# A change to a kernel

A Trainium2 kernel in raw Bass. Each change is traced through the code before it is run; then its result is given, and at the end why.

## The inputs

From the reference program:

~~~python
kernel_name = 'mk_recurrent_d1_jaxref_r4_b219f5'
_drawn_inputs = setup_inputs
def setup_inputs(seed: int=0):
    np.random.seed(seed)
    _w = jnp.asarray
    def _L0_attn_setup():
        import jax, jax.numpy as jnp
        import numpy as np
        BASE_THETA = 0.5
        K_DOP = 0.2
        K_NOR = 0.15
        K_SERO = 0.1
        DIM = 256
        key = jax.random.key(seed)
        ks = jax.random.split(key, 9)
        scale = 1.0 / np.sqrt(DIM)
        x = jax.random.normal(ks[0], (2, 512, DIM), dtype=jnp.float32)
        Wq = jax.random.normal(ks[1], (DIM, DIM), dtype=jnp.float32) * scale
        bq = jnp.zeros((DIM,), dtype=jnp.float32)
        Wk = jax.random.normal(ks[2], (DIM, DIM), dtype=jnp.float32) * scale
        bk = jnp.zeros((DIM,), dtype=jnp.float32)
        Wv = jax.random.normal(ks[3], (DIM, DIM), dtype=jnp.float32) * scale
        bv = jnp.zeros((DIM,), dtype=jnp.float32)
        Wo = jax.random.normal(ks[4], (DIM, DIM), dtype=jnp.float32) * scale
        bo = jnp.zeros((DIM,), dtype=jnp.float32)
        return {'x': x, 'Wq': Wq, 'bq': bq, 'Wk': Wk, 'bk': bk, 'Wv': Wv, 'bv': bv, 'Wo': Wo, 'bo': bo}
    _L0_attn_in = _L0_attn_setup()
    def _L0_ffn_setup():
        import jax, jax.numpy as jnp
        import numpy as np
        TOP_K = 2
        key = jax.random.key(seed)
        k1, k2, k3 = jax.random.split(key, 3)
        B, S, H, E = (4, 512, 256, 8)
        x = jax.random.normal(k1, (B, S, H), dtype=jnp.float32)
        gate_w = jax.random.normal(k2, (E, H), dtype=jnp.float32) / np.sqrt(H)
        gate_b = jnp.zeros((E,), dtype=jnp.float32)
        expert_w = jax.random.normal(k3, (E, H, H), dtype=jnp.float32) / np.sqrt(H)
        expert_b = jnp.zeros((E, H), dtype=jnp.float32)
        return {'x': x, 'gate_w': gate_w, 'gate_b': gate_b, 'expert_w': expert_w, 'expert_b': expert_b}
    _L0_ffn_in = _L0_ffn_setup()
    _d = {'L0_attn_x': _L0_attn_in['x'], 'L0_attn_Wq': _L0_attn_in['Wq'], 'L0_attn_bq': _L0_attn_in['bq'], 'L0_attn_Wk': _L0_attn_in['Wk'], 'L0_attn_bk': _L0_attn_in['bk'], 'L0_attn_Wv': _L0_attn_in['Wv'], 'L0_attn_bv': _L0_attn_in['bv'], 'L0_attn_Wo': _L0_attn_in['Wo'], 'L0_attn_bo': _L0_attn_in['bo'], 'L0_ffn_gate_w': _L0_ffn_in['gate_w'], 'L0_ffn_gate_b': _L0_ffn_in['gate_b'], 'L0_ffn_expert_w': _L0_ffn_in['expert_w'], 'L0_ffn_expert_b': _L0_ffn_in['expert_b']}
    _x0 = _d['L0_attn_x']
    _d['L0_attn_x'] = jax.random.normal(jax.random.fold_in(jax.random.key(seed), 1), (1, 4096, 256), dtype=_x0.dtype)
    del _x0
    return _d
def setup_inputs(seed=0):
    import zlib
    import numpy as np
    out = dict(_drawn_inputs(seed))
    spreads = {'L0_attn_bq': (0.0, 0.8),
     'L0_attn_bk': (0.0, 0.8),
     'L0_attn_bv': (0.0, 0.342),
     'L0_attn_bo': (0.0, 0.342),
     'L0_ffn_gate_b': (0.0, 0.8),
     'L0_ffn_expert_b': (0.0, 0.8)}
    factors = {}
    for name, (base, spread) in spreads.items():
        noise = np.random.default_rng([zlib.crc32(name.encode()), seed]).standard_normal(out[name].shape)
        drawn = base * np.exp(spread * noise) if base else spread * noise
        out[name] = jnp.asarray(drawn.astype(out[name].dtype))
    for name, factor in factors.items():
        out[name] = (out[name] * factor).astype(out[name].dtype)
    return out
~~~

## The kernel

This version passes the check below. Parts that the changes do not touch are left out, as marked.

~~~python
from contextlib import ExitStack
import concourse.bass as bass
from concourse import mybir
F32 = mybir.dt.float32
F32R = mybir.dt.float32r
I32 = mybir.dt.int32
U32 = mybir.dt.uint32
ALU = mybir.AluOpType
ACT = mybir.ActivationFunctionType
AX = mybir.AxisListType
P = 128
S = 4096
D = 256
KD = D // P
E = 8
NT = S // P
GT = 2
NG = NT // GT
GW = GT * P
BANK = 512
NE = E * D // BANK
GC = E + 2
CH = 1024
CPT = S // CH
CPB = 2 * CPT
NB = NT // 2
HPC = CH // BANK
EXP_LAG = 5
T_LAG = 6
EPS = 1e-5
RSQRT_MAGIC = float(0x5F3759DF)
def after(engine, semaphore, count):
    if not isinstance(count, int) or count > 0:
        engine.wait_ge(semaphore, count)
def after_both(engine, semaphore, count, done, done_count):
    if not isinstance(count, int):
        count = engine.to_reg(count)
    engine.wait_ge(done, done_count)
    engine.wait_ge(semaphore, count)
def there(index, end):
    return not isinstance(index, int) or 0 <= index < end
class Steps:
    def __init__(self, engine, semaphore):
        self.engine, self.semaphore, self.base, self.n = engine, semaphore, 0, 0
# ... lines 45 to 47 left out
    def wait(self):
        self.engine.wait_ge(self.semaphore, self.base + self.n)
# ... lines 50 to 54 left out
def build(nc, x, wq, wk, wv, wo_t, cols, gate_t, gate_b, expert_t, expert_b, bo, out):
# ... lines 56 to 58 left out
    with ctx:
        def sb(name, shape, dt=F32, where=ctx, side="left"):
            return where.enter_context(nc.sbuf_tensor(name, shape, dt, side=side))
        def ps(name, shape, where):
            return where.enter_context(nc.psum_tensor(name, shape, F32))
        def sem(name):
            return ctx.enter_context(nc.semaphore(name))
# ... lines 66 to 74 left out
        g_sb = sb("g_sb", [P, 2, GT, D])
        r_ready, t_ready, hi_done, lo_done = map(sem, ("r_ready", "t_ready", "hi_done", "lo_done"))
        g_stored = sem("g_stored")
        phase12 = ExitStack()
# ... lines 79 to 88 left out
        xn_ready = sem("xn_ready")
        with ExitStack() as ph:
# ... lines 91 to 113 left out
            qk_in, small_in, big_in = sem("qk_in"), sem("small_in"), [sem("big_in0"), sem("big_in1")]
            pool_const, wide_done = sem("pool_const"), sem("wide_done")
            products, w_hi, w_steps = sem("products"), sem("w_hi"), sem("w_steps")
# ... lines 117 to 120 left out
            x_part = [sem(f"x_part{n}") for n in range(XPARTS)]
            ln_steps, stats_done, shift_ready = sem("ln_steps"), sem("stats_done"), sem("shift_ready")
            with nc.Block() as block:
# ... lines 124 to 128 left out
                def _(sp):
                    for tile, src in ((cols_sb, cols), (wq_sb, wq), (wk_sb, wk)):
                        sp.dma_start(tile[:], src.rearrange("(k p) n -> p k n", p=P)).then_inc(qk_in, 16)
                    for tile, src in ((wv_sb, wv), (wo_sb, wo_t)):
                        sp.dma_start(tile[:], src.rearrange("(k p) n -> p k n", p=P)).then_inc(small_in, 16)
                    sp.dma_start(gw[:, :, 0:E], gate_t.rearrange("(k p) n -> p k n", p=P)).then_inc(small_in, 16)
                    sp.dma_start(gb_sb[:], gate_b).then_inc(small_in, 16)
                    sp.dma_start(bo_sb[:], bo).then_inc(small_in, 16)
                    sp.dma_start(eb[:], expert_b).then_inc(small_in, 16)
# ... lines 138 to 140 left out
                def _(pool):
                    nc.gpsimd.memset(ident[:], 0.0).then_inc(pool_const, 1)
                    nc.gpsimd.memset(ones[:], 1.0).then_inc(pool_const, 1)
                    nc.gpsimd.iota(expert_i[:], [[1, E]], base=0, channel_multiplier=0).then_inc(pool_const, 1)
# ... lines 145 to 150 left out
                def _(pe):
                    for acc, left, right, there_sem, count in ((ps_a, wq_sb, wk_sb, qk_in, 3), (ps_b, wv_sb, wo_sb, small_in, SMALL)):
# ... lines 153 to 192 left out
                def _(dve):
                    nc.vector.memset(gw[:, :, E:GC], 0.0).then_inc(w_steps, 1)
# ... lines 195 to 215 left out
                    nc.vector.tensor_copy(gw[:, :, E], ps_c[:, KD:2 * KD]).then_inc(w_steps, 1)
                    for t in range(GT):
                        nc.vector.tensor_copy(g_bias[:, t, 0:E + 1], ps_c[:, 8:9 + E])
# ... lines 219 to 245 left out
        xn_hi = sb("xn_hi", [P, KD, S], F32R)
        xn_lo = sb("xn_lo", [P, KD, S], F32R)
        vals = sb("vals", [P, NT, 2 * D], F32R)
        def query_half(j, half, dst):
            i = 0
            for k in range(KD):
                hi, lo = (a[:, k, half * P:(half + 1) * P] for a in (a_hi, a_lo))
                toks = bass.ds(j * GW, GW)
                for left, right in passes(hi, lo, xn_hi[:, k, toks], xn_lo[:, k, toks]):
                    mm = nc.tensor.matmul(dst, left, right, start=i == 0, stop=i == 3 * KD - 1)
                    i += 1
            mm.then_inc(t_ready, 1)
        def query_high(half, src):
            nc.scalar.activation(q_hi[:, half, :], src, ACT.Identity, bias=q_bias[:, half:half + 1]).then_inc(hi_done, 1)
        def query_low(half, src):
            nc.vector.scalar_tensor_tensor(q_lo[:, half, :], src, q_bias[:, half:half + 1], q_hi[:, half, :].bitcast(F32),
                                           ALU.add, ALU.subtract).then_inc(lo_done, 1)
        def row_terms(tile, par):
            src = r_all[:, bass.ds(tile, 1)]
# ... lines 265 to 306 stand in the diff
                        after(sp, xn_ready, f - 1)
                        sp.dma_start(x_in[:, par], x2[bass.ds(f * GW, GW), :].rearrange("(t p) d -> p t d", p=P)
                                     ).then_inc(x_loaded[par], 16)
                    def store(u, par):
                        sp.wait_ge(g_ready, u + 1)
                        sp.dma_start(g_dram[bass.ds(u * GW, GW), :].rearrange("(t p) d -> p t d", p=P),
                                     g_sb[:, par]).then_inc(g_stored, 16)
                    def body(j):
                        for p in range(2):
                            u = 2 * j + p
                            if there(u + 2, NG):
                                load(u + 2, p)
                            if there(u - 1, NG):
                                store(u - 1, 1 - p)
                    load(1, 1)
                    bodies(sp, body)
                    store(NG - 1, (NG - 1) % 2)
                @block.gpsimd
                def _(pool):
                    def keep(f, par):
                        after_both(pool, xt_lo, f + 1, pool_const, 4)
                        nc.gpsimd.tensor_copy(xn_hi[:, :, bass.ds(f * GW, GW)], st_hi[:, par].bitcast(F32))
                        nc.gpsimd.tensor_copy(xn_lo[:, :, bass.ds(f * GW, GW)], st_lo[:, par].bitcast(F32)
                                              ).then_inc(kept, 1)
                    def body(j):
                        for p in range(2):
                            if there(2 * j + p + 1, NG):
                                keep(2 * j + p + 1, 1 - p)
                    keep(0, 0)
                    bodies(pool, body)
                @block.tensor
                def _(pe):
                    def transposes(f):
                        pe.wait_ge(xn_ready, f + 1)
                        after(pe, xt_lo, f)
                        for t in range(GT):
                            for k in range(KD):
                                tr = nc.tensor.transpose(ps_x[:, k, t * P:(t + 1) * P], xn[:, t, k * P:(k + 1) * P],
                                                         ident[:])
                        tr.then_inc(xt_ready, 1)
                    def values_gates(f, par):
                        pe.wait_ge(xt_lo, f + 1)
                        after(pe, v_lo, f)
                        after(pe, wt_sb_ready, f)
                        for t in range(GT):
# ... lines 352 to 357 left out
                        mm.then_inc(vg_ready, 1)
                    def weights_t(u, par):
                        pe.wait_ge(w_ready, u + 1)
                        pe.wait_ge(v_lo, u + 1)
                        for t in range(GT):
                            tr = nc.tensor.transpose(ps_v[0:E, t, WT:BANK], wts[:, par, t, :], ident[:])
                        tr.then_inc(wt_ready, 1)
                    def bias_mix(u):
                        pe.wait_ge(wt_sb_ready, u + 1)
# ... lines 367 to 369 left out
                        mm.then_inc(yb_ready, 1)
                    def expert(u, par, t, b):
# ... lines 372 to 378 left out
                        mm.then_inc(ex_ready, 1)
                    def body(j):
                        for p in range(2):
                            u, f = 2 * j + p, 2 * j + p + 1
                            more = there(f, NG)
                            if more:
                                transposes(f)
                            weights_t(u, p)
                            expert(u, p, 0, 0)
                            expert(u, p, 0, 1)
                            bias_mix(u)
                            if more:
                                values_gates(f, 1 - p)
                            else:
                                pe.wait_ge(kept, 1)
                                for half in range(KD):
                                    query_half(0, half, ps_x[:, half, :])
                            expert(u, p, 0, 2)
                            expert(u, p, 0, 3)
                            for b in range(NE):
                                expert(u, p, 1, b)
# ... lines 400 to 403 left out
                def _(act):
# ... lines 405 to 412 left out
                    def split_xt(f, par):
                        act.wait_ge(xt_ready, f + 1)
                        after(act, ex_ready, 2 * NE * f - 2 * NE)
                        after(act, kept, f - 1)
                        nc.scalar.copy(st_hi[:, par], ps_x[:]).then_inc(xt_hi, 1)
                    def weights_t(u):
                        act.wait_ge(wt_ready, u + 1)
                        after(act, yb_ready, u)
                        nc.scalar.copy(wt_t[:].rearrange("e (t p) -> e t p", p=P), ps_v[0:E, :, WT:BANK]
                                       ).then_inc(wt_sb_ready, 1)
                    def split_v(f):
                        after_both(act, vg_ready, f + 1, w_hi, 4)
                        nc.scalar.copy(vals[:, bass.ds(f * GT, GT), 0:D], ps_v[:, :, 0:D]).then_inc(v_hi, 1)
                    def gate_exp(f):
                        act.wait_ge(ldiff_ready, f + 1)
                        nc.scalar.activation(gexp[:], ldiff[:], ACT.Exp).then_inc(gexp_ready, 1)
                    def tanh_acc(u, par):
                        act.wait_ge(y_done, u + 1)
                        after(act, g_ready, u)
                        nc.scalar.activation(tnh[:], acc[:, par], ACT.Tanh).then_inc(tnh_ready, 1)
                    def body(j):
                        for p in range(2):
                            u, f = 2 * j + p, 2 * j + p + 1
                            if there(f, NG):
                                split_xt(f, 1 - p)
                            weights_t(u)
                            if there(u - 1, NG):
                                tanh_acc(u - 1, 1 - p)
                            if there(u + 2, NG):
                                normalise(u + 2, p, j + 1 + p)
                            if there(f, NG):
                                split_v(f)
                                gate_exp(f)
                            else:
                                act.wait_ge(t_ready, KD)
                                for half in range(KD):
                                    query_high(half, ps_x[:, half, :])
# ... lines 450 to 456 left out
                def _(dve):
                    mix = Steps(dve, mix_steps)
                    gate = Steps(dve, gate_steps)
                    def split_xt(f, par):
                        dve.wait_ge(xt_hi, f + 1)
                        nc.vector.tensor_tensor(st_lo[:, par], ps_x[:], st_hi[:, par].bitcast(F32), ALU.subtract
                                                ).then_inc(xt_lo, 1)
                    def gate_logits(f):
                        dve.wait_ge(v_hi, f + 1)
# ... lines 466 to 472 left out
                    def gate_experts(f):
                        gate.wait()
                        nc.vector.tensor_tensor(ldiff[:], logits[:, :, 0:E], top[:, :, 0:1].broadcast_to([P, GT, E]),
                                                ALU.subtract).then_inc(ldiff_ready, 1)
# ... lines 477 to 479 left out
                    def gate_two(f):
                        dve.wait_ge(gexp_ready, f + 1)
# ... lines 482 to 492 left out
                    def gate_weights(f, par):
                        gate.wait()
                        nc.vector.scalar_tensor_tensor(wts[:, par], first[:], 0.5, ginv[:].broadcast_to([P, GT, E]),
                                                       ALU.mult, ALU.mult).then_inc(w_ready, 1)
                    def split_v(f):
                        nc.vector.tensor_tensor(vals[:, bass.ds(f * GT, GT), D:2 * D], ps_v[:, :, 0:D],
                                                vals[:, bass.ds(f * GT, GT), 0:D].bitcast(F32), ALU.subtract
                                                ).then_inc(v_lo, 1)
                    def expert(u, par, t, e):
                        b, half = e // 2, e % 2
                        if t == 0 and e == 0:
                            dve.wait_ge(w_ready, u + 1)
                        if half == 0:
                            dve.wait_ge(ex_ready, u * 2 * NE + (t * NE + b + 1))
                        if half == 1:
                            mix.wait()
                        elif e > 0:
                            dve.wait_ge(ex_used, u * 2 * NE + (t * NE + b))
# ... lines 511 to 517 left out
                        else:
                            new.then_inc(ex_used, 1)
                    def add_bias(u, par):
                        dve.wait_ge(yb_ready, u + 1)
                        dve.wait_ge(ex_used, u * 2 * NE + 2 * NE)
                        nc.vector.tensor_tensor(acc[:, par], ps_y[:], acc[:, par], ALU.add).then_inc(y_done, 1)
                    def silu(u, par):
                        dve.wait_ge(tnh_ready, u + 1)
                        after(dve, g_stored, 16 * u)
                        nc.vector.scalar_tensor_tensor(g_sb[:, par], tnh[:], 1.0, acc[:, par], ALU.add, ALU.mult
                                                       ).then_inc(g_ready, 1)
                    def body(j):
                        for p in range(2):
                            u, f = 2 * j + p, 2 * j + p + 1
                            more, earlier = there(f, NG), there(u - 1, NG)
                            between = {
                                1: lambda: earlier and silu(u - 1, 1 - p),
                                3: lambda: more and gate_logits(f),
                                4: lambda: more and gate_order(f),
                                5: lambda: more and split_v(f),
                                6: lambda: more and gate_experts(f),
                                8: lambda: more and gate_two(f),
                                10: lambda: more and gate_sum(f),
                                12: lambda: more and gate_weights(f, 1 - p),
                            }
                            if earlier:
                                add_bias(u - 1, 1 - p)
                            if more:
                                split_xt(f, 1 - p)
                            for n in range(GT * E):
                                expert(u, p, n // E, n % E)
                                if n in between:
                                    between[n]()
                                if n == E and not more:
                                    dve.wait_ge(hi_done, KD)
                                    for half in range(KD):
                                        query_low(half, ps_x[:, half, :])
                                    row_terms(0, 0)
                    split_xt(0, 0)
                    gate_logits(0)
                    gate_order(0)
                    gate_experts(0)
                    split_v(0)
                    gate_two(0)
                    gate_sum(0)
                    gate_weights(0, 0)
                    steps = (mix, gate)
                    ahead = [s.n for s in steps]
                    body(0)
                    per_body = [s.n - n for s, n in zip(steps, ahead)]
                    with dve.Fori(1, NG // 2 - 1) as j:
                        for s, n, by in zip(steps, ahead, per_body):
                            s.base, s.n = j * by, n
                        body(j)
                        assert [s.n for s in steps] == [n + by for n, by in zip(ahead, per_body)]
                    for s, n, by in zip(steps, ahead, per_body):
                        s.base, s.n = 0, n + by * (NG // 2 - 1)
# ... lines 575 to 632 stand in the diff
                    def body(j):
                        for p in range(2):
                            if there(2 * j - 2 + p, NT):
                                sp.wait_ge(y_ready, 2 * j - 1 + p)
                                sp.dma_start(out2[bass.ds((2 * j - 2 + p) * P, P), :], y_out[:, p]
                                             ).then_inc(y_stored[p], 16)
                            if there(2 * j + p, NT):
                                load(2 * j + p, p)
                    bodies3(sp, body)
                    for p in range(2):
                        sp.wait_ge(y_stored[p], 16 * NT // 2)
                @block.tensor
                def _(pe):
                    def queries(j):
                        for half in range(KD):
                            n, bank = q_use(j, half), half
                            after(pe, lo_done, n - 1)
                            query_half(j, half, ps_t[:, bank, 0:GW])
                    def score(c, bank):
                        i = 0
                        keys = slice((c % CPT) * CH + bank * BANK, (c % CPT) * CH + (bank + 1) * BANK)
                        row = slice(c // CPT * P, (c // CPT + 1) * P)
                        for k in range(KD):
                            for left, right in passes(q_hi[:, k, row], q_lo[:, k, row], xn_hi[:, k, keys], xn_lo[:, k, keys]):
                                mm = nc.tensor.matmul(ps_s[:, c % 2, bank * BANK:(bank + 1) * BANK], left, right,
# ... lines 658 to 660 left out
                    def transposes(j, c, half):
                        n = t_use(j, c, half)
                        after(pe, lo_done, n - 1)
                        for b in range(BANK // P):
                            key = half * BANK + b * P
                            tr = nc.tensor.transpose(ps_t[:, half, b * P:(b + 1) * P],
                                                     ring[:, (c - T_LAG) % CPB, key:key + P], ident[:])
                        tr.then_inc(t_ready, 1)
                    def weigh(j, c, half):
                        h = (c - T_LAG) % CPB
                        first = h % CPT == 0 and half == 0
                        if first:
                            tile = 2 * j + (c - T_LAG) // CPT
                            after(pe, out_read, tile - 1)
                        pe.wait_ge(lo_done, t_use(j, c, half) + 1)
                        o = ps_o3[:, h // CPT]
                        for b in range(BANK // P):
                            key_tile = (h % CPT) * (CH // P) + half * (BANK // P) + b
                            hi, lo = (p[:, half, b * P:(b + 1) * P] for p in (p_hi, p_lo))
                            end = h % CPT == CPT - 1 and half == 1 and b == BANK // P - 1
                            nc.tensor.matmul(o[:], hi, vals[:, key_tile, :], start=first and b == 0, stop=False,
                                             skip_group_check=True)
                            mm = nc.tensor.matmul(o[:, 0:D], lo, vals[:, key_tile, 0:D], start=False, stop=end,
                                                  skip_group_check=True)
                        mm.then_inc(pv_done, 1)
                    def body(j):
# ... lines 687 to 692 stand in the diff
                                after(pe, a_done, s - 1)
                                score(c, 0)
                            if use:
                                pe.wait_ge(exp_done, s - T_LAG + 1)
                                transposes(j, c, 0)
                                transposes(j, c, 1)
                            if used:
                                weigh(j - 1 if c == 0 else j, (c - 1) % CPB, 1)
                            if make:
                                if c == 0:
                                    pe.wait_ge(lo_done, q_wait)
                                    after(pe, a_done, s - 1)
                                    score(c, 0)
                                score(c, 1).then_inc(scores, 1)
                            if c == CPB - 1 and there(j + 1, NB):
# ... lines 708 to 713 stand in the diff
                    def split_p(j, c, half):
                        n = t_use(j, c, half)
                        act.wait_ge(t_ready, n + 1)
                        after(act, pv_done, 2 * CPB * j + 2 * (c - T_LAG) + half - 1)
                        nc.scalar.copy(p_hi[:, half], ps_t[:, half]).then_inc(hi_done, 1)
                    def split_q(j):
                        for half in range(KD):
                            act.wait_ge(t_ready, q_use(j, half) + 1)
                            query_high(half, ps_t[:, half, 0:GW])
                    def body(j):
                        for c in range(CPB):
                            s = CPB * j + c
                            if there(s - EXP_LAG, NB * CPB):
                                e = (c - EXP_LAG) % CPB
                                tile = 2 * j + (c - EXP_LAG) // CPT
                                if e % CPT == 0:
                                    act.wait_ge(bias_ready, tile + 1)
                                    after(act, rinv_ready, tile - 1)
                                nc.scalar.activation(ring[:, e], ring[:, e], ACT.Exp, scale=0.1,
                                                     bias=e_bias[:, e // CPT:e // CPT + 1],
                                                     accum_out=csum[:, e // CPT, e % CPT:e % CPT + 1]
                                                     ).then_inc(exp_done, 1)
                            if there(s - T_LAG, NB * CPB):
                                split_p(j, c, 0)
                                split_p(j, c, 1)
                            if c % CPT == 2 and there(s - 2 * CPT - 2, NB * CPB):
                                i, par = 2 * j + c // CPT - 2, c // CPT
                                act.wait_ge(pv_done, i * 2 * CPT + 2 * CPT)
                                act.wait_ge(rinv_ready, i + 1)
                                after(act, out_read, i)
                                nc.scalar.activation(o_lo[:], ps_o3[:, par, D:2 * D], ACT.Copy,
                                                     scale=rinv[:, par:par + 1]).then_inc(o_lo_ready, 1)
                            if c == CPB - 1 and there(j + 1, NB):
                                split_q(j + 1)
                            if there(s, NB * CPB):
                                act.wait_ge(scores, s + 1)
                                after(act, b_done, s - 1)
                                if c % CPT == 0:
                                    act.wait_ge(r_ready, 2 * j + c // CPT + 1)
                                nc.scalar.activation(th[:, c % 2], ps_s[:, c % 2], ACT.Tanh, scale=0.5,
                                                     bias=r_cur[:, c // CPT, 1:2])
                                nc.scalar.activation(tz[:, c % 2], ps_s[:, c % 2], ACT.Tanh,
                                                     bias=r_cur[:, c // CPT, 0:1]).then_inc(tanh_done, 1)
                    bodies3(act, body)
                @block.vector
                def _(dve):
                    def split_p(j, c, half):
                        dve.wait_ge(hi_done, t_use(j, c, half) + 1)
                        nc.vector.tensor_tensor(p_lo[:, half], ps_t[:, half], p_hi[:, half].bitcast(F32), ALU.subtract
                                                ).then_inc(lo_done, 1)
                    def split_q(j):
                        for half in range(KD):
                            dve.wait_ge(hi_done, q_use(j, half) + 1)
                            query_low(half, ps_t[:, half, 0:GW])
                    def body(j):
                        for c in range(CPB):
# ... lines 770 to 773 left out
                            if score_there:
                                dve.wait_ge(tanh_done, s)
                                nc.vector.scalar_tensor_tensor(th[:, k % 2], ps_s[:, k % 2], r_cur[:, par, 2:3],
                                                               th[:, k % 2], ALU.max, ALU.add).then_inc(a_done, 1)
                            if p_there:
                                split_p(j, c, 0)
                            if score_there:
                                dve.wait_ge(a_done, s)
                                if there(s - 1 - CPB, NB * CPB):
                                    dve.wait_ge(t_ready, t_use(j, c - 1 - CPB + T_LAG, 1) + 1)
                                nc.vector.scalar_tensor_tensor(ring[:, k], tz[:, k % 2], 1.5, th[:, k % 2],
                                                               ALU.mult, ALU.add).then_inc(b_done, 1)
                            if p_there:
                                split_p(j, c, 1)
                            if score_there:
                                dve.wait_ge(b_done, s)
                                nc.vector.tensor_reduce(cmax[:, par, k % CPT:k % CPT + 1], ring[:, k], AX.X, ALU.max
                                                        ).then_inc(max_done, 1)
                                if k % CPT == CPT - 1:
                                    dve.wait_ge(max_done, s)
                                    nc.vector.tensor_reduce(nmax[:, par:par + 1], cmax[:, par], AX.X, ALU.max,
                                                            negate=True).then_inc(nmax_done, 1)
                                    dve.wait_ge(nmax_done, tile + 1)
                                    after(dve, exp_done, CPT * (tile - 1))
                                    nc.vector.tensor_scalar(e_bias[:, par:par + 1], nmax[:, par:par + 1], 0.1, None,
                                                            ALU.mult).then_inc(bias_ready, 1)
                            if c % CPT == 1 and there(s - 2 * CPT - 1, NB * CPB):
                                i, q = 2 * j + c // CPT - 2, c // CPT
                                dve.wait_ge(exp_done, CPT * i + CPT)
                                nc.vector.tensor_reduce(rsum[:, q:q + 1], csum[:, q], AX.X, ALU.add).then_inc(rsum_done, 1)
                                dve.wait_ge(rsum_done, i + 1)
                                nc.vector.reciprocal(rinv[:, q:q + 1], rsum[:, q:q + 1]).then_inc(rinv_ready, 1)
                            if c % CPT == 2 and there(s - 2 * CPT - 2, NB * CPB):
                                i, q = 2 * j + c // CPT - 2, c // CPT
                                dve.wait_ge(o_lo_ready, i + 1)
                                after(dve, y_ready, i - 1)
                                nc.vector.scalar_tensor_tensor(att[:, q], ps_o3[:, q, 0:D], rinv[:, q:q + 1], o_lo[:],
                                                               ALU.mult, ALU.add).then_inc(out_read, 1)
# ... lines 812 to 819 left out
                def _(pool):
                    def finish(i, par, uses):
                        a = att[:, par]
                        pool.wait_ge(out_read, i + 1)
                        nc.gpsimd.tensor_tensor(a, a, o_bias[:], ALU.add).then_inc(fin_steps, 1)
                        pool.wait_ge(fin_steps, 2 * i + 1)
                        pool.wait_ge(xg_loaded[par], 32 * uses)
                        nc.gpsimd.tensor_tensor(a, a, g_in3[:, par], ALU.mult).then_inc(fin_steps, 1)
                        pool.wait_ge(fin_steps, 2 * i + 2)
                        after(pool, y_stored[par], 16 * (uses - 1))
                        nc.gpsimd.tensor_tensor(y_out[:, par], a, x_in3[:, par], ALU.add).then_inc(y_ready, 1)
                    def body(j):
                        for p in range(2):
                            if there(2 * j - 2 + p, NT):
                                finish(2 * j - 2 + p, p, j)
# ... lines 835 to 864 left out
~~~

## The check

Each version is built for the chip and then run in the instruction-level simulator with its race detector on. The run must end, and the outputs must be finite and agree with the reference within bounds. A version can fail by a data race, a semaphore race, a deadlock, NaN or inf, wrong values, a read of memory that it has not written, or a refusal by the build. The simulator fills memory that was never written with NaN and refuses most reads of bytes that still belong to an earlier tile. The race detector takes semaphore waits and drains, with what follows from them, as order. Queue order serves between TensorE's matmuls and transposes, except in the row-tile case below; on another engine it does not order a compute instruction's write after an earlier compute instruction's read, whatever the distance. It also counts as data races, when nothing orders them, two engines on one PSUM bank and 32-partition quadrant, reads included; two matmuls from different row tiles of one tiling mode into one bank and quadrant; and two Pool instructions in which different Q7 cores both read or both write the same 16 partitions, the cores being counted from each operand's start partition. A wait on an engine's compute instruction covers its earlier compute instructions. Most reads of SBUF or PSUM bytes last written under another tensor's name are refused, padding included.

## Change 1, to the kernel above

~~~diff
--- before.py
+++ after.py
@@ -265,42 +265,42 @@
             for n, factor in enumerate((1.0, 0.5, -1.0)):
                 last = nc.vector.tensor_scalar(r_cur[:, par, n:n + 1], src, factor, None, ALU.mult)
             last.then_inc(r_ready, 1)
-        with ExitStack() as ph:
-            x_in = sb("x_in", [P, 2, GT, D], F32, ph)
-            st_hi = sb("st_hi", [P, 2, KD, GW], F32R, ph)
-            st_lo = sb("st_lo", [P, 2, KD, GW], F32R, ph)
-            logits = sb("logits", [P, GT, GC], F32, ph)
-            top = sb("top", [P, GT, 8], F32, ph)
-            which = sb("which", [P, GT, 8], U32, ph)
-            ldiff = sb("ldiff", [P, GT, E], F32, ph)
-            gexp = sb("gexp", [P, GT, E], F32, ph)
-            gsum = sb("gsum", [P, GT, 1], F32, ph)
-            ginv = sb("ginv", [P, GT, 1], F32, ph)
-            first = sb("first", [P, GT, E], F32, ph)
-            second = sb("second", [P, GT, E], F32, ph)
-            wts = sb("wts", [P, 2, GT, E], F32, ph)
-            wt_t = sb("wt_t", [E, GW], F32, ph)
-            acc = sb("acc", [P, 2, GT, D], F32, ph)
-            tnh = sb("tnh", [P, GT, D], F32, ph)
-            ps_x = ps("ps_x", [P, KD, GW], ph)
-            ps_v = ps("ps_v", [P, GT, BANK], ph)
-            ps_y = ps("ps_y", [P, GT, D], ph)
-            ps_e = [ps(f"ps_e{n}", [P, BANK], ph) for n in range(NE)]
-            VG = D + GC
-            WT = BANK - P
-            x_loaded = [sem("x_loaded0"), sem("x_loaded1")]
-            xt_ready, xt_hi, xt_lo, kept = map(sem, ("xt_ready", "xt_hi", "xt_lo", "kept"))
-            gate_steps, ldiff_ready, gexp_ready = map(sem, ("gate_steps", "ldiff_ready", "gexp_ready"))
-            w_ready, wt_ready, wt_sb_ready = map(sem, ("w_ready", "wt_ready", "wt_sb_ready"))
-            yb_ready, y_done, vg_ready, v_hi, v_lo = map(sem, ("yb_ready", "y_done", "vg_ready", "v_hi", "v_lo"))
-            ex_ready, ex_used, tnh_ready, g_ready = map(sem, ("ex_ready", "ex_used", "tnh_ready", "g_ready"))
-            mix_steps = sem("mix_steps")
-            def bodies(engine, body):
-                body(0)
-                with engine.Fori(1, NG // 2 - 1) as j:
-                    body(j)
-                body(NG // 2 - 1)
-            with nc.Block() as block:
+        with nc.Block() as block:
+            with ExitStack() as ph:
+                x_in = sb("x_in", [P, 2, GT, D], F32, ph)
+                st_hi = sb("st_hi", [P, 2, KD, GW], F32R, ph)
+                st_lo = sb("st_lo", [P, 2, KD, GW], F32R, ph)
+                logits = sb("logits", [P, GT, GC], F32, ph)
+                top = sb("top", [P, GT, 8], F32, ph)
+                which = sb("which", [P, GT, 8], U32, ph)
+                ldiff = sb("ldiff", [P, GT, E], F32, ph)
+                gexp = sb("gexp", [P, GT, E], F32, ph)
+                gsum = sb("gsum", [P, GT, 1], F32, ph)
+                ginv = sb("ginv", [P, GT, 1], F32, ph)
+                first = sb("first", [P, GT, E], F32, ph)
+                second = sb("second", [P, GT, E], F32, ph)
+                wts = sb("wts", [P, 2, GT, E], F32, ph)
+                wt_t = sb("wt_t", [E, GW], F32, ph)
+                acc = sb("acc", [P, 2, GT, D], F32, ph)
+                tnh = sb("tnh", [P, GT, D], F32, ph)
+                ps_x = ps("ps_x", [P, KD, GW], ph)
+                ps_v = ps("ps_v", [P, GT, BANK], ph)
+                ps_y = ps("ps_y", [P, GT, D], ph)
+                ps_e = [ps(f"ps_e{n}", [P, BANK], ph) for n in range(NE)]
+                VG = D + GC
+                WT = BANK - P
+                x_loaded = [sem("x_loaded0"), sem("x_loaded1")]
+                xt_ready, xt_hi, xt_lo, kept = map(sem, ("xt_ready", "xt_hi", "xt_lo", "kept"))
+                gate_steps, ldiff_ready, gexp_ready = map(sem, ("gate_steps", "ldiff_ready", "gexp_ready"))
+                w_ready, wt_ready, wt_sb_ready = map(sem, ("w_ready", "wt_ready", "wt_sb_ready"))
+                yb_ready, y_done, vg_ready, v_hi, v_lo = map(sem, ("yb_ready", "y_done", "vg_ready", "v_hi", "v_lo"))
+                ex_ready, ex_used, tnh_ready, g_ready = map(sem, ("ex_ready", "ex_used", "tnh_ready", "g_ready"))
+                mix_steps = sem("mix_steps")
+                def bodies(engine, body):
+                    body(0)
+                    with engine.Fori(1, NG // 2 - 1) as j:
+                        body(j)
+                    body(NG // 2 - 1)
                 @block.sync
                 def _(sp):
                     def load(f, par):
@@ -575,58 +575,58 @@
                     body(NG // 2 - 1)
                     add_bias(NG - 1, (NG - 1) % 2)
                     silu(NG - 1, (NG - 1) % 2)
-        phase12.close()
-        with ExitStack() as ph:
-            th = sb("th", [P, 2, CH], F32, ph)
-            tz = sb("tz", [P, 2, CH], F32, ph)
-            ring = sb("ring", [P, CPB, CH], F32, ph)
-            p_hi = sb("p_hi", [P, 2, BANK], F32R, ph)
-            p_lo = sb("p_lo", [P, 2, BANK], F32R, ph)
-            cmax = sb("cmax", [P, 2, CPT], F32, ph)
-            nmax = sb("nmax", [P, 2], F32, ph)
-            e_bias = sb("e_bias", [P, 2], F32, ph)
-            csum = sb("csum", [P, 2, CPT], F32, ph)
-            rsum = sb("rsum", [P, 2], F32, ph)
-            rinv = sb("rinv", [P, 2], F32, ph)
-            o_lo = sb("o_lo", [P, D], F32, ph)
-            att = sb("att", [P, 2, D], F32, ph)
-            x_in3 = sb("x_in3", [P, 2, D], F32, ph)
-            g_in3 = sb("g_in3", [P, 2, D], F32, ph)
-            y_out = g_sb[:, 0]
-            ps_s = ps("ps_s", [P, 2, CH], ph)
-            ps_t = ps("ps_t", [P, 2, BANK], ph)
-            ps_o3 = ps("ps_o3", [P, 2, 2 * D], ph)
-            xg_loaded = [sem("xg_loaded0"), sem("xg_loaded1")]
-            y_stored = [sem("y_stored0"), sem("y_stored1")]
-            scores, tanh_done, a_done, b_done, max_done = map(sem, ("scores", "tanh_done", "a_done", "b_done", "max_done"))
-            nmax_done, bias_ready, exp_done, pv_done = map(sem, ("nmax_done", "bias_ready", "exp_done", "pv_done"))
-            rsum_done, rinv_ready, o_lo_ready, out_read = map(sem, ("rsum_done", "rinv_ready", "o_lo_ready", "out_read"))
-            fin_steps, y_ready = sem("fin_steps"), sem("y_ready")
-            PER_BODY = 2 * CPB + KD
-            def t_use(j, c, half):
-                q_uses = 2 if not isinstance(j, int) or j < NB else 2 - KD
-                before = 0
-                if c < 0:
-                    c, before = c + CPB, PER_BODY
-                return j * PER_BODY + (2 * (c - T_LAG) + half + q_uses - before)
-            def q_use(j, half):
-                if isinstance(j, int) and j == 0:
-                    return half
-                return j * PER_BODY + (t_use(-1, CPB - 1, 1) + 1 + half)
-            def bodies3(engine, body):
-                body(0)
-                body(1)
-                with engine.Fori(2, NB - 1) as j:
-                    body(j)
-                body(NB - 1)
-                body(NB)
-            with nc.Block() as block:
+            phase12.close()
+            with ExitStack() as ph:
+                ring = sb("ring", [P, CPB, CH], F32, ph)
+                th = sb("th", [P, 2, CH], F32, ph)
+                tz = sb("tz", [P, 2, CH], F32, ph)
+                p_hi = sb("p_hi", [P, 2, BANK], F32R, ph)
+                p_lo = sb("p_lo", [P, 2, BANK], F32R, ph)
+                cmax = sb("cmax", [P, 2, CPT], F32, ph)
+                nmax = sb("nmax", [P, 2], F32, ph)
+                e_bias = sb("e_bias", [P, 2], F32, ph)
+                csum = sb("csum", [P, 2, CPT], F32, ph)
+                rsum = sb("rsum", [P, 2], F32, ph)
+                rinv = sb("rinv", [P, 2], F32, ph)
+                o_lo = sb("o_lo", [P, D], F32, ph)
+                att = sb("att", [P, 2, D], F32, ph)
+                x_in3 = sb("x_in3", [P, 2, D], F32, ph)
+                g_in3 = sb("g_in3", [P, 2, D], F32, ph)
+                y_out = g_sb[:, 0]
+                ps_s = ps("ps_s", [P, 2, CH], ph)
+                ps_t = ps("ps_t", [P, 2, BANK], ph)
+                ps_o3 = ps("ps_o3", [P, 2, 2 * D], ph)
+                xg_loaded = [sem("xg_loaded0"), sem("xg_loaded1")]
+                y_stored = [sem("y_stored0"), sem("y_stored1")]
+                scores, tanh_done, a_done, b_done, max_done = map(sem, ("scores", "tanh_done", "a_done", "b_done", "max_done"))
+                nmax_done, bias_ready, exp_done, pv_done = map(sem, ("nmax_done", "bias_ready", "exp_done", "pv_done"))
+                rsum_done, rinv_ready, o_lo_ready, out_read = map(sem, ("rsum_done", "rinv_ready", "o_lo_ready", "out_read"))
+                fin_steps, y_ready = sem("fin_steps"), sem("y_ready")
+                PER_BODY = 2 * CPB + KD
+                def t_use(j, c, half):
+                    q_uses = 2 if not isinstance(j, int) or j < NB else 2 - KD
+                    before = 0
+                    if c < 0:
+                        c, before = c + CPB, PER_BODY
+                    return j * PER_BODY + (2 * (c - T_LAG) + half + q_uses - before)
+                def q_use(j, half):
+                    if isinstance(j, int) and j == 0:
+                        return half
+                    return j * PER_BODY + (t_use(-1, CPB - 1, 1) + 1 + half)
+                def bodies3(engine, body):
+                    body(0)
+                    body(1)
+                    with engine.Fori(2, NB - 1) as j:
+                        body(j)
+                    body(NB - 1)
+                    body(NB)
                 @block.sync
                 def _(sp):
                     def load(i, par):
                         after(sp, y_ready, i - 1)
                         if isinstance(i, int) and i == 0:
                             sp.wait_ge(g_stored, 16 * NG)
+                            sp.wait_ge(scores, 1)
                         rows = bass.ds(i * P, P)
                         sp.dma_start(x_in3[:, par], x2[rows, :]).then_inc(xg_loaded[par], 16)
                         sp.dma_start(g_in3[:, par], g_dram[rows, :]).then_inc(xg_loaded[par], 16)
@@ -687,6 +687,8 @@
                         for c in range(CPB):
                             s = CPB * j + c
                             make, use, used = there(s, NB * CPB), there(s - T_LAG, NB * CPB), there(s - T_LAG - 1, NB * CPB)
+                            if isinstance(s, int) and s == 1:
+                                pe.wait_ge(y_done, NG)
                             if make and c == 0:
                                 q_wait = q_use(j, 1) + 1
                             if make and c > 0:
@@ -708,6 +710,7 @@
                                 queries(j + 1)
                             if use:
                                 weigh(j, c, 0)
+                    pe.wait_ge(kept, NG)
                     bodies3(pe, body)
                 @block.scalar
                 def _(act):
~~~

### Trace

1. Hunks in order.
- Hunk 1: the second phase's `nc.Block()` now opens before its tensors; those tensors, semaphores and `bodies` are otherwise unchanged.
- Hunk 2: `phase12.close()` and the third phase's tensors move inside the same block, and the second `with nc.Block()` goes. `ring` is allocated before `th` and `tz`. `load(0, 0)` gains `sp.wait_ge(scores, 1)`.
- Hunk 3: PE gains `pe.wait_ge(y_done, NG)` at s == 1.
- Hunk 4: PE gains `pe.wait_ge(kept, NG)` before `bodies3`.

2. What is removed is the block boundary between the phases. Every phase 3 write into reused SBUF or PSUM now needs a semaphore chain. NT = 32, NG = 16, CPB = 8, NB = 16, T_LAG = 6.

3. PSUM by size. Phase 2: `ps_x` 2 KiB is bank 0, `ps_v` banks 1 and 2, `ps_y` bank 3, `ps_e` banks 4 to 7. Phase 3: `ps_s` banks 0 to 3, `ps_t` 4 and 5, `ps_o3` 6 and 7. All eight banks are taken each time, so this order follows from stack allocation.

4. Can `score(0, 0)` hit bank 0 while `ps_x` is being read? At j = 0, `q_wait = q_use(0, 1) + 1` = 2, and `pe.wait_ge(lo_done, q_wait)` stands before it. The two `query_low` calls give lo_done 2, behind `dve.wait_ge(hi_done, KD)`, so ACT's `query_high` reads are finished too. Bank 0 is ordered.

5. `score(0, 1)` writes bank 1, once half of `ps_v`. Its last readers are DVE `split_v(15)` and the gate logits, run in the last body's p = 0, before `query_low` at p = 1, and ACT `weights_t(15)`, issued before `query_high` on ACT. A wait on a compute instruction covers the engine's earlier compute instructions, so lo_done 2 covers both. PE's own writes there are in queue order.

6. At s = 1, `score(1, 0)` and `score(1, 1)` write banks 2 and 3. Bank 3 is `ps_y`, read last by `add_bias(15)`. The added `pe.wait_ge(y_done, NG)` sits at the top of the c == 1 trip, before `score(c, 0)`. y_done reaches 16 exactly at `add_bias(15)`, which itself waits `ex_used` 128*15 + ... in the kernel's own count, u*8 + 8 = 128, so the `ps_e` reads are finished.

7. Banks 4 to 7: first `transposes` at c = 6, `queries(1)` at c = 7, `weigh` from c = 6. All come after the s = 1 wait. During s = 0 ACT reads banks 0 and 1 only, and PE writes those two while DVE may still read 3 to 7: no shared bank.

8. SBUF, left side. Phase 2 after `vals`: `x_in`, `st_hi`, `st_lo` at 4096 bytes each, about 0.7 KiB of small tiles, `wt_t` 1024, `acc` 4096, `tnh` 2048: about 20 KiB. `ring` is 8*1024*4 = 32768 bytes, so it covers all of it; `th` and the rest lie above. Had `th` stayed first, ACT's s = 0 write would have met `x_in` and `st_hi`; now it does not touch phase 2's left tensors.

9. `ring[:, 0]` lies over `x_in`. DVE writes it at s = 1 after `tanh_done` and `dve.wait_ge(a_done, s)`. The chain back is tanh_done, scores, lo_done, hi_done, ACT's earlier `normalise` calls. Are `ring[:, 1]` and `ring[:, 2]` free of Pool's `keep(15)` reads of `st_hi` and `st_lo`? PE's `pe.wait_ge(kept, NG)` precedes the first score, hence scores and tanh_done. PE's own reads of them are earlier in its stream.

10. `ring[:, 3]` and `ring[:, 4]` lie over `wts`, `wt_t`, `acc`, `tnh`. The late accesses are DVE `silu(15)` and ACT's last `tanh_acc`. DVE order alone would not free them for a later DVE write, but `dve.wait_ge(a_done, 1)` waits on an instruction after `silu(15)` and covers it; `silu` waits `tnh_ready` 16, which covers `tanh_acc`. `wt_t` and `wts` reads by PE precede scores. Ordered.

11. `th`, `tz`, `p_hi`, `x_in3`, `g_in3` may land on the `phase12` tensors, whose lines are left out. PE's reads of weights end before scores 1. Printed DVE and ACT uses of them end by lo_done 2. DVE work after `query_low` names `r_all`, `acc`, `wts`, `tnh` and PSUM, though part of `expert` is left out. ACT's first `th` write waits `scores` 1, so the chain includes ACT's own earlier reads.

12. DMA: `load(0, 0)` waits `g_stored` 256 and now `scores` 1; `load(1, 1)` follows on the same sequencer, so both waits precede it. `g_dram` reads thus follow all 16 stores. `y_out` reuses `g_sb[:, 0]`; Pool writes it after `xg_loaded[par]`, issued only after g_stored 256. Closed.

13. Data produced in phase 2: `xn_hi` and `xn_lo` are complete by kept 16, which matters since `score` reads the keys of every group. `vals` is written by `split_v` on ACT and DVE before hi_done and lo_done 2. `r_cur[:, 0]` is guarded by `r_ready`. Lines 770 to 773 are left out.

14. Deadlock? SP waits scores, needing DVE's `query_low` and Pool's `keep(15)`; neither needs SP's phase 3 loads. SP issues `store(15)` first, on `g_ready` 16, independent of phase 3. PE at s = 1 waits y_done, whose inputs `yb_ready` and `ex_ready` PE issued long before. DVE reaches `add_bias(15)` before any phase 3 wait. No cycle.

15. Semaphore races: kept, y_done and scores each have one incrementing engine in one queue, and no clear is added. g_stored 256 is the full total, so no partial DMA count can meet it.

16. Space: the same phase 3 tensors are only reordered. Each engine is now registered twice in one block; nothing printed shows a rule either way, and the Trainium skill does not say.

17. Forecast: no printed fault is found. The riskiest access is PE's write of banks 2 and 3 against DVE's tail, closed by `pe.wait_ge(y_done, NG)`; next is ACT's s = 0 write of `th`, kept off `x_in` by placing `ring` first. The remaining risk is in hidden `phase12` tensors and the doubled block entries. A pass is expected.

Verdict before the run: it passes the check (chance of passing: 79 in 100).

### Result

The version passed the check.

## Why change 1 passed

A near version failed with a data race:

~~~text
RaceCondition: Single-core race (core 0)
WRITE(ring) without proper synchronization with prior op READ(st_hi) which is Pool instruction #39, but this WRITE is only synchronized with Pool instructions through #38.
Prior Instruction I-579 :  PL TensorCopy out=[dt.float32r@xn_hi_set:R[Pool_tmp_584][[8192, 128], [4096, 2], [1, 256]]] in=[dt.float32@st_hi_set:[[1024, 128], [1, 512]]] 
[cut]
~~~

From that version to this one:

~~~diff
--- before.py
+++ after.py
@@ -711,4 +711,5 @@
                             if use:
                                 weigh(j, c, 0)
+                    pe.wait_ge(kept, NG)
                     bodies3(pe, body)
                 @block.scalar
~~~

The merged block leaves no boundary between the phases, so `ring` may be written while Pool still copies out of `st_hi` and `st_lo`. `ring` is 32768 bytes and comes first; by the printed shapes `ring[:, 1]` and `ring[:, 2]` likely cover those two tiles. The line that keeps it right is `pe.wait_ge(kept, NG)`. PE passes it only after all 16 `keep` calls, then scores; `scores` orders ACT's tanh, `tanh_done` orders DVE, and DVE writes `ring`.

The near version lacks exactly that line. Its remaining waits on `kept` reach less far: PE's `pe.wait_ge(kept, 1)`, and ACT's `after(act, kept, f - 1)`, which at f = 15 asks for 14 and so covers `keep(0)` to `keep(13)`. The message shows this gap: WRITE(ring) is synchronized through Pool #38, and the open READ(st_hi) is #39, the first copy of a `keep`. Its output offset is a register and its input is printed without an offset, so it is likely `keep(14)` from the last loop trip, with `keep(15)` behind it. The deciding rule is the checker's: a semaphore chain must order the write after the other engine's read. The Trainium skill likewise says the engines run in parallel and synchronize only through semaphores.

On a chip. No chip run of this version is shown, and a pass in the simulator leaves that open.

The trace in hindsight. The forecast was right. Step 9 decided it: it followed `pe.wait_ge(kept, NG)` through scores and tanh_done to the `ring` writes, the pair in the near version's message. It named only `keep(15)`; a wait for 16 also covers `keep(14)`, the likelier pair. False words in step 6: "128*15 + ..."; the `ex_used` count is 15*8 + 8 = 128, which the step also gives. Step 8 is imprecise: had `th` stayed first, the s = 0 write of `th[:, 0]`, 4096 bytes, would have met `x_in` alone; `st_hi` would lie under `th[:, 1]`, written at s = 1, and `tz[:, 0]` would have met `st_lo`. Step 17 ranks banks 2 and 3 as riskiest; the near run failed on `ring` over `st_hi`, while removing the `y_done` wait is not run. Steps 11, 13 and 16 rested partly on left-out lines or unknown builder behaviour; the pass settles for the checker the doubts about the hidden `phase12` tensors and about engines registered twice in one block.

To carry over. When two phases are merged into one block and share memory, check for each reused tile that its last reader on every engine, Pool's copies included, is covered by a wait on it or, for a compute reader, by a wait on a later compute instruction of its engine or a drain, since an earlier wait for a lower count leaves the last trips open.
